# A change to a kernel

A Trainium2 kernel in raw Bass. Each change is traced through the code before it is run; then its result is given, and at the end why.

## The inputs

The reference program's inputs, by name, type and shape:

~~~text
x: float32 [32, 56, 128]
ctx_1024: float32 [32, 1500, 128]
L0_attn_Wq: float32 [128, 128]
L0_attn_Wk: float32 [128, 128]
L0_attn_Wv: float32 [128, 128]
L0_attn_Wa: float32 [128, 16]
L0_attn_Wg: float32 [128, 128]
L0_attn_Wo: float32 [128, 128]
L0_attn_A_log: float32 [16]
L0_attn_dt_bias: float32 [16]
L0_attn_rms_w: float32 [8]
L0_xattn_Wq: float32 [128, 128]
L0_xattn_bq: float32 [128]
L0_xattn_Wk: float32 [128, 128]
L0_xattn_bk: float32 [128]
L0_xattn_Wv: float32 [128, 128]
L0_xattn_bv: float32 [128]
L0_ffn_Wr: float32 [8, 128]
L0_ffn_Wg: float32 [8, 512, 128]
L0_ffn_Wu: float32 [8, 512, 128]
L0_ffn_Wd: float32 [8, 128, 512]
L1_attn_wq: float32 [128, 128]
L1_attn_wk: float32 [128, 128]
L1_attn_wv: float32 [128, 128]
L1_attn_wo: float32 [128, 128]
L1_xattn_Wq: float32 [128, 128]
L1_xattn_bq: float32 [128]
L1_xattn_Wk: float32 [128, 128]
L1_xattn_bk: float32 [128]
L1_xattn_Wv: float32 [128, 128]
L1_xattn_bv: float32 [128]
L1_xattn_Wo: float32 [128, 128]
L1_xattn_bo: float32 [128]
L1_ffn_router_w: float32 [128, 8]
L1_ffn_w1: float32 [8, 128, 512]
L1_ffn_b1: float32 [8, 512]
L1_ffn_w2: float32 [8, 512, 128]
L1_ffn_b2: float32 [8, 128]
L1_ffn_sw1: float32 [128, 512]
L1_ffn_sb1: float32 [512]
L1_ffn_sw2: float32 [512, 128]
L1_ffn_sb2: float32 [128]
~~~

## The kernel

This version passes the check below. Parts that the changes do not touch are left out, as marked.

~~~python
from contextlib import ExitStack
import numpy as np
import concourse.bass as bass
from concourse import mybir
F32 = mybir.dt.float32
F32R = mybir.dt.float32r
ALU = mybir.AluOpType
ACT = mybir.ActivationFunctionType
AX_X = mybir.AxisListType.X
B, L, D = 32, 56, 128
NT = B * L
S = 1500
H, DH = 16, 8
G, HG = 4, 4
CH = 4
CW = NT // CH
PAIRS = B // 2
ST, SW = 12, S // 12
SB = 500
# ... lines 20 to 65 left out
    return np.concatenate(parts, axis=1), at
def spread(ap, axis, n):
    ap = ap.unsqueeze(axis)
    shape = list(ap.shape)
    shape[axis] = n
    return ap.broadcast_to(shape)
def chunk(t, c):
    return t[:, c * CW:(c + 1) * CW]
class Flow:
    CREDIT = 2
    def __init__(self, sem, per=1):
        self.sem, self.per = sem, per
    def inc(self, instruction):
        instruction.then_inc(self.sem, 1)
    def wait(self, engine, slot, k=None):
        k = self.per if k is None else k
        engine.wait_ge(self.sem, slot * self.per + (self.CREDIT * self.per + k))
def give(engine, *flows):
    for f in flows:
        engine.sem_inc(f.sem, f.CREDIT * f.per)
def rolled(engine, n, slot, lag=None, slot2=None):
# ... lines 87 to 110 left out
class Shared:
    def semaphore(self, name):
        self.semaphores.append(self.nc.alloc_semaphore(name=name))
        return self.semaphores[-1]
def normalize(g, tag):
    nc = g.nc
    with ExitStack() as ctx:
        sem = lambda n: g.semaphore(f"{tag}_{n}")
        sq = ctx.enter_context(nc.sbuf_tensor(f"{tag}_sq", [128, NT], F32))
        sd = ctx.enter_context(nc.sbuf_tensor(f"{tag}_sd", [128, NT], F32))
        centred, squared, var_done, logged, rooted, normed = (
# ... lines 122 to 153 left out
def setup(g):
    nc = g.nc
    with ExitStack() as ctx:
        stream_in, filled = g.semaphore("stream_in"), g.semaphore("filled")
# ... lines 158 to 189 left out
def retention(g):
    nc, c_ = g.nc, g.c
    with ExitStack() as ctx:
        sem = lambda n: g.semaphore(f"ret_{n}")
        sb = lambda n, s, t=F32: ctx.enter_context(nc.sbuf_tensor(f"ret_{n}", s, t))
        qt = sb("qt", [128, NT])
        xk = sb("xk", [128, 2, NT])
        ot = sb("ot", [128, NT])
# ... lines 198 to 201 left out
        projected, squared, summed, rooted, scaled, copied = (
# ... lines 203 to 284 left out
        part = [sb(f"part{u}", [128, 2, 2 * L]) for u in range(2)]
        qb = [sb(f"qb{u}", [128, 2, H, L]) for u in range(2)]
        dm = [sb(f"dm{u}", [128, H, L]) for u in range(2)]
        vs = [sb(f"vs{u}", [128, D]) for u in range(2)]
# ... lines 289 to 292 left out
        parted, spreadq, dmade, v_out, v_copied, d_out, exped, masked, scored, weighed, pved, own, reduced = (
# ... lines 294 to 304 left out
                            t = nc.gpsimd.tensor_tensor(qb[u][:, k], spread(q, 1, H), spread(c_["head_of"], 2, L), ALU.mult)
# ... lines 306 to 321 left out
                            mm = nc.tensor.matmul(g.ps[:, 2 + k, 0:CW], c_["after"], dm[u][:, 8 * k:8 * k + 8, :], start=True, stop=True)
# ... lines 323 to 422 left out
def project_back(g, tag, weight, source, bias=None):
    nc = g.nc
    with ExitStack() as ctx:
        projected, added = (g.semaphore(f"{tag}_{n}") for n in ("projected", "added"))
# ... lines 427 to 442 left out
def context_attention(g):
    nc, c_ = g.nc, g.c
    scale = 1.0 / float(np.float32(D) ** 0.5)
    with ExitStack() as ctx:
        sem = lambda n: g.semaphore(f"ctx_{n}")
        flow = lambda n, per=1: Flow(sem(n), per)
        sb = lambda n, s, t=F32: ctx.enter_context(nc.sbuf_tensor(f"ctx_{n}", s, t))
        qq = sb("qq", [128, 2, NT])
        zt = sb("zt", [128, NT])
        q_out, q_done, k_out, k_done = sem("q_out"), sem("q_done"), sem("k_out"), sem("k_done")
# ... lines 453 to 473 left out
        ct = [sb(f"ct{k}", [128, 3, SB]) for k in range(2)]
        part = [sb(f"part{u}", [128, 2, 2 * L]) for u in range(2)]
# ... lines 476 to 479 left out
        loaded = [sem(f"loaded{w}") for w in range(4)]
        parted, turned, c_copied, scored, peaked, exped, inverted, p_turned, p_copied, pved, divided, z_turned, z_copied = (
            flow(n, k) for n, k in (("parted", 1), ("turned", 6), ("c_copied", 6), ("scored", 1), ("peaked", 3), ("exped", 1),
                                    ("inverted", 1), ("p_turned", 3), ("p_copied", 3), ("pved", 1), ("divided", 1), ("z_turned", 1), ("z_copied", 1)))
        SUMS, TURN = slice(0, 128), slice(128, 256)
        with nc.Block() as block:
# ... lines 486 to 496 left out
            def _(pe):
# ... lines 498 to 509 left out
                def weigh(p, w):
                    z_copied.wait(pe, p - 1)
                    for n in range(3):
                        p_copied.wait(pe, p, n + 1)
                        for t in range(4 * n, 4 * n + 4):
                            for k in range(2):
                                mm = nc.tensor.matmul(g.bank(7)[64 * k:64 * k + L, SUMS], pt[:, t, 64 * k:64 * k + L], cx[w][k][:, t, :],
                                                      start=(t == 0), stop=(t == ST - 1), skip_group_check=True)
                    pved.inc(mm)
# ... lines 519 to 553 left out
            def _(act):
                give(act, c_copied, exped)
                def exponentials(p, u):
# ... lines 557 to 559 left out
                    exped.inc(nc.scalar.activation(pr[u][:].rearrange("p (n s) -> p n s", n=3), g.ps[:, 4:7, 0:SB], ACT.Exp,
                                                   bias=small[:, u, 2:3], scale=scale, accum_out=small[:, u, 3:4]))
# ... lines 562 to 571 left out
            def _(dve):
# ... lines 573 to 592 left out
                def peaks(p, u):
                    scored.wait(dve, p)
                    exped.wait(dve, p - 2)
                    c = g.bank(6)[:, SB + 4:SB + 5]
                    peaked.inc(v.tensor_reduce(small[:, u, 0:1], g.ps[:, 4:7, 0:SB], mybir.AxisListType.XY, ALU.max))
                    peaked.wait(dve, p, 1)
                    peaked.inc(v.tensor_tensor(small[:, u, 1:2], small[:, u, 0:1], c, ALU.add))
                    peaked.wait(dve, p, 2)
                    peaked.inc(v.tensor_scalar(small[:, u, 2:3], c, small[:, u, 1:2], scale, ALU.subtract, ALU.mult))
# ... lines 602 to 619 left out
def choose(g, tag, router, capacity=None):
    nc, c_ = g.nc, g.c
    with ExitStack() as ctx:
        sem = lambda n: g.semaphore(f"{tag}_{n}")
        sb = lambda n: ctx.enter_context(nc.sbuf_tensor(f"{tag}_{n}", [128, TT, E], F32))
        sc, hot1, hot2, rest, tmp, w1, w2, pos1, pos2, scan = (sb(n) for n in ("sc", "hot1", "hot2", "rest", "tmp", "w1", "w2", "pos1", "pos2", "scan"))
        row = ctx.enter_context(nc.sbuf_tensor(f"{tag}_row", [128, 8, TT], F32))
        logits_out, centred, exped, stepped, counted, ready, weights_out, copied, kept = (
# ... lines 628 to 631 left out
        with nc.Block() as block:
# ... lines 633 to 648 left out
            def _(act):
                act.wait_ge(centred, 1)
                nc.scalar.activation(sc[:], tmp[:], ACT.Exp).then_inc(exped, 1)
                act.wait_ge(weights_out, 1)
                for k in range(4):
                    n = min(4, TT - 4 * k) * 128
                    nc.scalar.copy(g.ct[:, k * 512:k * 512 + n], g.bank(5 + k if k < 3 else 0)[0:E, 0:n]).then_inc(copied, 1)
                act.wait_ge(copied, 4)
            @block.sync
            def _(sp):
                sp.wait_ge(copied, 4)
                sp.dma_start(g.ct_dram, g.ct[:]).then_inc(kept, 16)
                sp.wait_ge(kept, 16)
            @block.vector
            def _(dve):
# ... lines 664 to 671 left out
                v.tensor_tensor(tmp[:], tiles(0), wide(0), ALU.subtract).then_inc(centred, 1)
                dve.wait_ge(exped, 1)
# ... lines 674 to 714 left out
                v.tensor_tensor(w1[:], w1[:], wide(5), ALU.mult).then_inc(ready, 1)
def experts_relu(g):
    nc, c_ = g.nc, g.c
    UN = CH * FT
    with ExitStack() as ctx:
        sem = lambda n: g.semaphore(f"ffn_{n}")
        flow = lambda n, per=1: Flow(sem(n), per)
        sb = lambda n, s, t=F32: ctx.enter_context(nc.sbuf_tensor(f"ffn_{n}", s, t))
# ... lines 723 to 727 left out
        loaded = [sem(f"loaded{u}") for u in range(2)]
        zeroed, added = sem("zeroed"), sem("added")
        scaled, up_out, rectified, hidden, down_out = (flow(n, k) for n, k in (
            ("scaled", CH), ("up_out", UN), ("rectified", UN), ("hidden", UN), ("down_out", UN)))
        with nc.Block() as block:
            @block.sync
            def _(sp):
                def slot(e, u, h):
                    down_out.wait(sp, e - 2)
                    sp.dma_start(wg[u][:], g.d["FWgT"][e]).then_inc(loaded[u], 16)
                    sp.dma_start(wu[u][:], g.d["FWuT"][e]).then_inc(loaded[u], 16)
                    sp.dma_start(wd[u][:].rearrange("p (f d) -> p f d", d=D), g.d["FWdT"][e].rearrange("(f p) d -> p f d", p=128)).then_inc(loaded[u], 16)
                    sp.dma_start(cb[u][:], spread(g.ct_dram[e], 0, 128)).then_inc(loaded[u], 16)
                rolled(sp, E, slot)
            @block.tensor
            def _(pe):
# ... lines 744 to 752 left out
                def slot(e, u, h):
                    for j in range(UN):
                        c, f = divmod(j, FT)
                        if j == 0:
                            pe.wait_ge(loaded[u], 64 * h + 64)
# ... lines 758 to 779 left out
            def _(dve):
                nc.vector.memset(zeros[:], 0.0).then_inc(zeroed, 1)
                give(dve, scaled, hidden)
                def slot(e, u, h):
                    dve.wait_ge(loaded[u], 64 * h + 64)
# ... lines 785 to 793 left out
                for c in range(CH):
                    nc.vector.tensor_tensor(chunk(g.xt, c), chunk(g.xt, c), g.bank(c)[:, 0:CW], ALU.add).then_inc(added, 1)
# ... lines 796 to 799 left out
def causal_attention(g):
    nc, c_ = g.nc, g.c
    scale = DH ** -0.5
    with ExitStack() as ctx:
        sem = lambda n: g.semaphore(f"rot_{n}")
        flow = lambda n, per=1: Flow(sem(n), per)
        sb = lambda n, s, t=F32: ctx.enter_context(nc.sbuf_tensor(f"rot_{n}", s, t))
        xq = sb("xq", [128, 2, NT])
        kt, ot = sb("kt", [128, NT]), sb("ot", [128, NT])
        turned = sb("turned", [128, 2, CW])
        qt = xq[:, 1, :]
        q_out, q_read, half, whole, copied = sem("q_out"), sem("q_read"), sem("half"), sem("whole"), sem("copied")
        sums_begun = sem("sums_begun")
        with nc.Block() as block:
            @block.tensor
            def _(pe):
                n = 0
                for c in range(CH):
                    for plain, swapped in (("RwqT", "RwqS"), ("RwkT", "RwkS")):
# ... lines 819 to 821 left out
                        nc.tensor.matmul(g.bank(2 * (n % 2) + 1)[:, 0:CW], g.w[swapped][:], chunk(g.xn, c), start=True, stop=True).then_inc(q_out, 1)
                        n += 1
            @block.scalar
            def _(act):
                nc.scalar.copy(xq[:, 0, :], g.xn[:]).then_inc(copied, 1)
                act.wait_ge(copied, 1)
            @block.vector
            def _(dve):
                n = 0
                for c in range(CH):
                    for to in (qt, kt[:]):
                        dve.wait_ge(q_out, n + 1)
# ... lines 834 to 836 left out
                        nc.vector.tensor_tensor(wide(turned[:, 1, :]), wide(g.bank(2 * (n % 2) + 1)[:, 0:CW]), by("sin"), ALU.mult).then_inc(half, 1)
                        dve.wait_ge(half, n + 1)
                        nc.vector.tensor_tensor(chunk(to, c), turned[:, 0, :], turned[:, 1, :], ALU.add).then_inc(whole, 1)
                        dve.wait_ge(whole, n + 1)
                        n += 1
        part = [sb(f"part{u}", [128, 2, 2 * L]) for u in range(2)]
# ... lines 843 to 845 left out
        vs = [sb(f"vs{u}", [128, 2, D]) for u in range(2)]
# ... lines 847 to 849 left out
        parted, spreadk, v_out, v_copied, scored, hidden, peaked, centred, exped, summed, divided, p_turned, p_copied, pved, own, reduced = (
# ... lines 851 to 853 left out
        padded = sem("padded")
        with nc.Block() as block:
            @block.gpsimd
            def _(pool):
                give(pool, spreadk, centred)
                def slot(p, u, h, scores, weights, sums):
                    if scores:
                        scored.wait(pool, p - 2)
# ... lines 862 to 865 left out
                    if weights:
                        peaked.wait(pool, p - 1)
# ... lines 868 to 871 left out
            def _(pe):
                give(pe, v_out, scored, p_turned, pved)
                def slot(p, u, h, scores, weights, sums):
# ... lines 875 to 891 left out
                    if scores:
                        v_copied.wait(pe, p - 1)
# ... lines 894 to 898 left out
                    if sums:
                        q = p - 2
                        p_copied.wait(pe, q)
                        v_copied.wait(pe, q)
                        own.wait(pe, q - 1)
# ... lines 904 to 914 left out
            def _(act):
                give(act, parted, v_copied, exped, p_copied)
                def slot(p, u, h, scores, weights, sums):
                    if scores:
                        scored.wait(act, p - 2)
                        v_out.wait(act, p - 2)
# ... lines 921 to 930 left out
                    if scores:
                        v_out.wait(act, p)
# ... lines 933 to 936 left out
            def _(dve):
# ... lines 938 to 941 left out
                def slot(p, u, h, scores, weights, sums):
                    if scores:
                        scored.wait(dve, p)
# ... lines 945 to 951 left out
                    if weights:
                        q, a = p - 1, ss[1 - u]
                        exped.wait(dve, q)
                        summed.inc(nc.vector.tensor_reduce(st[:, 1 - u, 1, :], a[:], AX_X, ALU.add))
                        summed.wait(dve, q, 1)
                        summed.inc(nc.vector.reciprocal(st[:, 1 - u, 2, :], st[:, 1 - u, 1, :]))
                        summed.wait(dve, q, 2)
                        p_turned.wait(dve, q - 2)
                        divided.inc(nc.vector.tensor_tensor(pp[1 - u][:, :, 0:L], a[:], spread(st[:, 1 - u, 2, :], 2, L), ALU.mult))
                    if sums:
# ... lines 962 to 964 left out
                        mask = c_["head_in_group"].rearrange("p (n v) -> p v n", v=2)
                        for k in range(2):
                            t = nc.vector.tensor_tensor(om[:, k], g.ps[:, 6:8, k * 2 * L:(k + 1) * 2 * L].rearrange("p v (n i) -> p v n i", i=L),
                                                        spread(mask, 3, L), ALU.mult)
                        own.inc(t)
                        own.wait(dve, q)
                        reduced.inc(nc.vector.tensor_reduce(ot[:, bass.ds(q * (2 * L), 2 * L)].rearrange("p (k i) -> p k i", k=2),
                                                            om[:].rearrange("p k v n i -> p k i (v n)"), AX_X, ALU.add))
                staged(dve, PAIRS, slot)
                reduced.wait(dve, PAIRS - 1)
        project_back(g, "roto", g.w["RwoT"][:], ot[:])
def head_attention(g):
    nc, c_ = g.nc, g.c
# ... lines 978 to 984 stand in the diff
        sb = lambda n, s, t=F32: ctx.enter_context(nc.sbuf_tensor(f"hat_{n}", s, t))
# ... lines 986 to 1023 stand in the diff
                        k_low.wait(sp, q)
                        scored.wait(sp, q - 2)
                        for n, part in enumerate((kh[1 - u], kl, kh[1 - u])):
                            for j in range(G):
                                sp.dma_start(k3[1 - u][32 * n:32 * n + 32, j, :].bitcast(F32), part[32 * j:32 * j + 32, :].bitcast(F32)).then_inc(placed[1 - u], 16)
# ... lines 1029 to 1049 stand in the diff
                        picked.wait(pe, q - 1)
                        v_copied.wait(pe, q)
                    for n, w in ((0, 3), (3, 1)):
# ... lines 1053 to 1124 stand in the diff
                for c in range(CH):
                    for n in range(2):
                        mm = nc.tensor.matmul(g.bank(c)[:, 0:CW], g.w[f"HWo{n}"][:], chunk(ot[:, n, :], c), start=(n == 0), stop=(n == 1))
                    mm.then_inc(projected, 1)
# ... lines 1129 to 1154 stand in the diff
                                    act.wait_ge(placed[u], 12 * 16 * h)
                            k_out.wait(act, p, n + 1)
                            k_high.inc(nc.scalar.activation(kh[u][:, n * SB:(n + 1) * SB], g.bank(MISC)[:, 0:SB], ACT.Identity, bias=g.w["Hbk"][:, 0:1]))
                            k_low.wait(act, p - 1, n + 1)
                            k_full.inc(nc.scalar.activation(kf[:, n * SB:(n + 1) * SB], g.bank(MISC)[:, 0:SB], ACT.Identity, bias=g.w["Hbk"][:, 0:1]))
# ... lines 1160 to 1183 stand in the diff
                            cols = slice(n * SB, (n + 1) * SB)
                            k_high.wait(pool, p, n + 1)
                            k_full.wait(pool, p, n + 1)
                            k_low.inc(nc.gpsimd.tensor_tensor(kl[:, cols], kf[:, cols], kh[u][:, cols].bitcast(F32), ALU.subtract))
                staged(pool, B, slot)
# ... lines 1189 to 1200 stand in the diff
                    own.inc(v.tensor_tensor(om[:], g.bank(PV)[:, 0:3 * L].rearrange("p (h i) -> p h i", h=3),
                                            spread(c_["head_of_three"], 2, L), ALU.mult))
                    own.wait(dve, q)
                    normed.wait(dve, q - 1)
# ... lines 1205 to 1261 stand in the diff
                normed.wait(dve, B - 1)
                for c in range(CH):
                    for n in range(2):
                        t = v.tensor_scalar(chunk(ot[:, n, :], c), chunk(ot[:, n, :], c), g.w["Hbv2"][:, n:n + 1], None, ALU.add)
                    t.then_inc(biased, 1)
                for c in range(CH):
                    dve.wait_ge(projected, c + 1)
                    x = chunk(g.xt, c)
                    v.scalar_tensor_tensor(out=x, in0=g.bank(c)[:, 0:CW], scalar=g.w["Hbo"][:, 0:1], in1=x, op0=ALU.add, op1=ALU.add).then_inc(added, 1)
                dve.wait_ge(added, CH)
def staged(engine, n, slot):
    slot(0, 0, 0, True, False, False)
    slot(1, 1, 0, True, True, False)
# ... lines 1275 to 1281 left out
def experts_silu(g):
    nc, c_ = g.nc, g.c
    UN = CH * FT
    N = E + 1
    with ExitStack() as ctx:
        sem = lambda n: g.semaphore(f"moe_{n}")
        flow = lambda n, per=1: Flow(sem(n), per)
        sb = lambda n, s, t=F32: ctx.enter_context(nc.sbuf_tensor(f"moe_{n}", s, t))
# ... lines 1290 to 1294 left out
        loaded = [sem(f"loaded{u}") for u in range(2)]
        tenthed, kept, weights_in, added = sem("tenthed"), sem("kept"), sem("weights_in"), sem("added")
        up_out, rectified, hidden, down_out = (flow(n, UN) for n in ("up_out", "rectified", "hidden", "down_out"))
        with nc.Block() as block:
            @block.sync
            def _(sp):
                sp.wait_ge(tenthed, 1)
                sp.dma_start(g.ct9_dram[E:N], tenth[:]).then_inc(kept, 16)
                sp.dma_start(g.ct9_dram[0:E], g.ct[:]).then_inc(kept, 16)
                sp.wait_ge(kept, 32)
                sp.dma_start(cts[:], g.ct9_dram).then_inc(weights_in, 16)
                def slot(e, u, h):
                    down_out.wait(sp, e - 2)
                    sp.dma_start(w1[u][:], g.d["Mw1"][e]).then_inc(loaded[u], 16)
                    sp.dma_start(w2[u][:].rearrange("p (f d) -> p f d", d=D), g.d["Mw2"][e].rearrange("(f p) d -> p f d", p=128)).then_inc(loaded[u], 16)
                    sp.dma_start(b1[u][:], g.d["Mb1"][e]).then_inc(loaded[u], 16)
                    sp.dma_start(cb[u][:], spread(g.ct9_dram[e], 0, 128)).then_inc(loaded[u], 16)
                rolled(sp, N, slot)
            @block.tensor
            def _(pe):
# ... lines 1315 to 1323 left out
                def slot(e, u, h):
                    for j in range(UN):
                        c, f = divmod(j, FT)
                        if j == 0:
                            pe.wait_ge(loaded[u], 64 * h + 64)
# ... lines 1329 to 1338 left out
            def _(act):
                give(act, rectified)
                def slot(e, u, h):
                    act.wait_ge(loaded[u], 64 * h + 64)
# ... lines 1343 to 1348 left out
            def _(dve):
                nc.vector.memset(tenth[:], 0.1).then_inc(tenthed, 1)
                give(dve, hidden)
                def slot(e, u, h):
                    dve.wait_ge(loaded[u], 64 * h + 64)
# ... lines 1354 to 1359 left out
                for c in range(CH):
                    nc.vector.tensor_tensor(chunk(g.xt, c), chunk(g.xt, c), g.bank(c)[:, 0:CW], ALU.add).then_inc(added, 1)
# ... lines 1362 to 1364 left out
    experts_silu(g)
def padded_heads(a):
    out = np.zeros((2, G, 32, a.shape[1]), a.dtype)
    by_head = a.reshape(G, HG, DH, a.shape[1])
    for i in range(3):
        out[0, :, 9 * i:9 * i + DH] = by_head[:, i]
    out[1, :, 0:DH] = by_head[:, 3]
    return out.reshape(2, 128, a.shape[1])
SMALL = {
    "Wq": ("L0_attn_Wq", lambda a: a), "Wk": ("L0_attn_Wk", lambda a: a), "Wv": ("L0_attn_Wv", lambda a: a),
    "Wa": ("L0_attn_Wa", lambda a: a), "Wg": ("L0_attn_Wg", lambda a: a), "Wo": ("L0_attn_Wo", lambda a: a),
    "A_log": ("L0_attn_A_log", lambda a: np.tile(a, (128, 1))), "dt_bias": ("L0_attn_dt_bias", lambda a: np.tile(a, (128, 1))),
    "FWrT": ("L0_ffn_Wr", lambda a: a.T), "Rrouter": ("L1_ffn_router_w", lambda a: a),
# ... lines 1378 to 1385 stand in the diff
    "HWo0": ("L1_xattn_Wo", lambda a: padded_heads(a.T)[0]), "HWo1": ("L1_xattn_Wo", lambda a: padded_heads(a.T)[1]),
    "Hbo": ("L1_xattn_bo", lambda a: a[:, None]),
    "XWq": ("L0_xattn_Wq", lambda a: a), "XWkT": ("L0_xattn_Wk", lambda a: a.T), "XWv": ("L0_xattn_Wv", lambda a: a),
    "Xbq": ("L0_xattn_bq", lambda a: a[:, None]), "Xbk": ("L0_xattn_bk", lambda a: a[:, None]), "Xbv": ("L0_xattn_bv", lambda a: a[:, None]),
    "rms_w": ("L0_attn_rms_w", lambda a: np.tile(a, H)[:, None]),
}
def layouts(inputs):
    x = {"xT": inputs["x"].reshape(NT, D).T, "consts": constants()[0], "ctx": inputs["ctx_1024"],
         "FWgT": inputs["L0_ffn_Wg"].transpose(0, 2, 1), "FWuT": inputs["L0_ffn_Wu"].transpose(0, 2, 1),
         "FWdT": inputs["L0_ffn_Wd"].transpose(0, 2, 1), "ctxT": inputs["ctx_1024"].transpose(0, 2, 1),
         "Mw1": np.concatenate([inputs["L1_ffn_w1"], inputs["L1_ffn_sw1"][None]]),
         "Mw2": np.concatenate([inputs["L1_ffn_w2"], inputs["L1_ffn_sw2"][None]]),
         "Mb1": np.concatenate([inputs["L1_ffn_b1"], inputs["L1_ffn_sb1"][None]]).reshape(E + 1, FT, 128).transpose(0, 2, 1),
# ... lines 1399 to 1402 left out
def decoder(nc, d, out, upto=99):
    g = Shared()
    g.nc, g.d, g.small = nc, d, list(SMALL) + ["Mb2"]
    with ExitStack() as ctx:
        g.semaphores = []
        sb = lambda n, s, t=F32: ctx.enter_context(nc.sbuf_tensor(n, s, t))
        g.xt, g.xn = sb("xt", [128, NT]), sb("xn", [128, NT])
# ... lines 1410 to 1414 left out
        g.ps = ctx.enter_context(nc.psum_tensor("banks", [128, 8, 512], F32))
        g.bank = lambda k: g.ps[:, k, :]
        g.ct = sb("ct", [E, NT])
# ... lines 1418 to 1446 left out
~~~

## The check

Each version is built for the chip and then run in the instruction-level simulator with its race detector on. The run must end, and the outputs must be finite and agree with the reference within bounds. A version can fail by a data race, a semaphore race, a deadlock, NaN or inf, wrong values, a read of memory that it has not written, or a refusal by the build. The simulator fills memory that was never written with NaN and refuses most reads of bytes that still belong to an earlier tile. The race detector takes semaphore waits and drains, with what follows from them, as order. Queue order serves between TensorE's matmuls and transposes, except in the row-tile case below; on another engine it does not order a compute instruction's write after an earlier compute instruction's read, whatever the distance. It also counts as data races, when nothing orders them, two engines on one PSUM bank and 32-partition quadrant, reads included; two matmuls from different row tiles of one tiling mode into one bank and quadrant; and two Pool instructions in which different Q7 cores both read or both write the same 16 partitions, the cores being counted from each operand's start partition. A wait on an engine's compute instruction covers its earlier compute instructions. Most reads of SBUF or PSUM bytes last written under another tensor's name are refused, padding included.

## Change 1, to the kernel above

~~~diff
--- before.py
+++ after.py
@@ -978,7 +978,11 @@
     scale = DH ** -0.5
     QW = HG * L
     V9 = DH + 1
-    PEAKS = 2 * G * 3
+    ROWS = H * L // 128
+    PEAKS = ROWS * 3
+    IT = ST // 2
+    AT = [5, 4, 4, 4, 4, 0]
+    BEFORE = [sum(AT[:i]) for i in range(IT)]
     with ExitStack() as ctx:
         sem = lambda n: g.semaphore(f"hat_{n}")
         flow = lambda n, per=1: Flow(sem(n), per)
@@ -986,38 +990,45 @@
         ct = [sb(f"ct{u}", [128, S]) for u in range(2)]
         kf, kl = sb("kf", [128, S]), sb("kl", [128, S], F32R)
         kh = [sb(f"kh{u}", [128, S], F32R) for u in range(2)]
-        qn = sb("qn", [128, L], F32R)
-        qm = [sb(f"qm{u}", [128, HG, L], F32R) for u in range(2)]
+        qm = [sb(f"qm{u}", [128, H, L], F32R) for u in range(2)]
         k3 = [sb(f"k3{u}", [128, G, S], F32R) for u in range(2)]
         q3 = [sb(f"q3{u}", [128, G, QW], F32R) for u in range(2)]
-        qf, qs = sb("qf", [96, G, L]), sb("qs", [96, G, L], F32R)
+        qs = sb("qs", [96, G, NT])
         vs = [sb(f"vs{u}", [SW, ST, H, V9]) for u in range(2)]
-        pb = [sb(f"pb{k}", [SW, H * L]) for k in range(3)]
-        tops, top = sb("tops", [128, 2 * G, 3]), sb("top", [128, 2 * G])
+        pb = [sb(f"pb{k}", [SW, H * L]) for k in range(4)]
+        tops, top = sb("tops", [128, ROWS, 3]), sb("top", [128, ROWS])
         om, on, rc = sb("om", [128, 3, L]), sb("on", [128, 2, L]), sb("rc", [128, 2, L])
         ot = sb("ot", [128, 2, NT])
         loaded, placed = ([sem(f"{n}{u}") for u in range(2)] for n in ("loaded", "placed"))
-        (n_out, n_copied, n_spread, k_full, v_out, v_copied, q_out, q_split, q_spread, peak_out, peaked, topped, top_out, shifted, k_out, k_high, k_low,
+        (qm_made, k_full, v_out, v_copied, q_spread, peak_out, peaked, topped, top_out, shifted, k_out, k_high, k_low,
          scored, exped, summed, own, picked, sum_out, inverted, normed) = (flow(n, k) for n, k in (
-            ("n_out", 1), ("n_copied", 1), ("n_spread", 1), ("k_full", 3),
-            ("v_out", 3), ("v_copied", 3), ("q_out", 1), ("q_split", 3), ("q_spread", 1), ("peak_out", PEAKS), ("peaked", PEAKS),
+            ("qm_made", 1), ("k_full", 3), ("v_out", 3), ("v_copied", 3), ("q_spread", 1), ("peak_out", PEAKS), ("peaked", PEAKS),
             ("topped", 1), ("top_out", 1), ("shifted", 1), ("k_out", 3), ("k_high", 3), ("k_low", 3),
             ("scored", ST), ("exped", ST), ("summed", ST), ("own", 1), ("picked", 2), ("sum_out", 1), ("inverted", 1), ("normed", 1)))
         projected, filled, added, biased = sem("projected"), sem("filled"), sem("added"), sem("biased")
+        q_out, q_full, q_high, q_low, q_in = (sem(n) for n in ("q_out", "q_full", "q_high", "q_low", "q_in"))
         MISC, PV, PK, LAST = 7, 6, 4, 5
-        NEXT, SUMS = G * L, G * L + L
-        V_AT, Q_AT, K_AT = 1, 5, 7
-        AT = [2, 3, 3, 3, 2, 1, 2, 3, 3, 2, 0, 0]
-        BEFORE = [sum(AT[:t]) for t in range(ST)]
-        peak_of = lambda m: (m % G, (m // G) % 2, m // (2 * G))
+        qh, ql = ot[:, 0, :].bitcast(F32R), ot[:, 1, :]
+        peak_of = lambda m: (m % ROWS, m // ROWS)
+        from_third = lambda p: not isinstance(p, int) or p >= 3
         with nc.Block() as block:
             @block.sync
             def _(sp):
+                def spread_queries():
+                    for n, part in enumerate((g.xn, g.xn, ql)):
+                        if n == 0:
+                            sp.wait_ge(q_full, CH)
+                        if n == 2:
+                            sp.wait_ge(q_low, CH)
+                        for j in range(G):
+                            sp.dma_start(qs[32 * n:32 * n + 32, j, :], part[32 * j:32 * j + 32, :]).then_inc(q_in, 16)
                 def slot(p, u, h, keys, maxima, sums):
                     if keys:
                         v_out.wait(sp, p - 2)
                         k_out.wait(sp, p - 2)
                         sp.dma_start(ct[u][:], g.d["ctxT"][p]).then_inc(loaded[u], 16)
+                    if isinstance(p, int) and p == 1:
+                        spread_queries()
                     if maxima:
                         q = p - 1
                         k_high.wait(sp, q)
@@ -1029,21 +1040,22 @@
                 staged(sp, B, slot)
             @block.tensor
             def _(pe):
-                give(pe, n_out, v_out, q_out, peak_out, top_out, k_out, scored, summed, sum_out)
-                pe.wait_ge(filled, 7)
+                give(pe, v_out, peak_out, top_out, k_out, scored, summed, sum_out)
+                for c in range(CH):
+                    nc.tensor.matmul(g.bank(c)[:, 0:CW], g.w["HWqT"][:], chunk(g.xn, c), start=True, stop=True).then_inc(q_out, 1)
                 def sum_weights(q):
                     picked.wait(pe, q)
-                    normed.wait(pe, q - 1)
-                    nc.tensor.matmul(g.bank(MISC)[:, SUMS:SUMS + L], c_["spread_sum"], on[:, 0, :], start=True, stop=True)
-                    sum_out.inc(nc.tensor.matmul(g.bank(MISC)[:, SUMS + L:SUMS + 2 * L], c_["spread_sum4"], on[:, 1, :], start=True, stop=True))
+                    inverted.wait(pe, q - 1)
+                    nc.tensor.matmul(g.bank(MISC)[:, 0:L], c_["spread_sum"], on[:, 0, :], start=True, stop=True)
+                    sum_out.inc(nc.tensor.matmul(g.bank(MISC)[:, L:2 * L], c_["spread_sum4"], on[:, 1, :], start=True, stop=True))
                 def peaks(q, u, m0, n):
                     for m in range(m0, m0 + n):
-                        peaked.wait(pe, *((q, m - 1) if m >= 2 else (q - 1, PEAKS - 1 + m)))
+                        peaked.wait(pe, *((q, m - 1) if m >= 2 else (q - 1, PEAKS)))
                         if m == 1:
                             shifted.wait(pe, q - 1)
-                        j, r, c = peak_of(m)
-                        peak_out.inc(nc.tensor.matmul(g.bank(PK + m % 2)[0:2 * L, 0:SB], qm[1 - u][32 * j:32 * j + 32, 2 * r:2 * r + 2, :],
-                                                      kh[1 - u][32 * j:32 * j + 32, c * SB:(c + 1) * SB], start=True, stop=True))
+                        r, c = peak_of(m)
+                        peak_out.inc(nc.tensor.matmul(g.bank(PK + m % 2)[:, 0:SB], qm[u][:].rearrange("p h i -> p (h i)")[:, r * 128:r * 128 + 128],
+                                                      kh[u][:, c * SB:(c + 1) * SB], start=True, stop=True))
                 def weigh(q, u, t):
                     exped.wait(pe, q, t + 1)
                     if t == 0:
@@ -1053,72 +1065,72 @@
                         for j in range(G):
                             mm = nc.tensor.matmul(g.bank(PV)[32 * j:32 * j + V9 * w, n * L:(n + w) * L],
                                                   vs[u][:, t, HG * j + n:HG * j + n + w, :].rearrange("p h e -> p (h e)"),
-                                                  pb[t % 3][:, (HG * j + n) * L:(HG * j + n + w) * L],
+                                                  pb[t % 4][:, (HG * j + n) * L:(HG * j + n + w) * L],
                                                   start=(t == 0 and n == 0), stop=(t == ST - 1), skip_group_check=True)
                     summed.inc(mm)
+                def score(q, u, t):
+                    exped.wait(pe, *((q, t - 1) if t >= 2 else (q - 1, ST - 1 + t)))
+                    for j in range(G):
+                        mm = nc.tensor.matmul(g.bank(2 * (t % 2) + j // 2)[0:SW, (j % 2) * QW:(j % 2 + 1) * QW],
+                                              k3[u][:, j, t * SW:(t + 1) * SW], q3[u][:, j, :], start=True, stop=True)
+                    scored.inc(mm)
+                def values(q, u, n):
+                    if n == 0:
+                        k_full.wait(pe, q)
+                    else:
+                        v_copied.wait(pe, q, n)
+                    for i in range(4 * n, 4 * n + 4):
+                        mm = nc.tensor.matmul(g.bank(MISC)[0:SW, (i % 4) * D:(i % 4 + 1) * D], ct[u][:, i * SW:(i + 1) * SW],
+                                              g.w["HWvT"][:], start=True, stop=True)
+                    v_out.inc(mm)
+                def some_keys(p, u, h, n):
+                    if n == 0:
+                        pe.wait_ge(loaded[u], 16 * h + 16)
+                        v_copied.wait(pe, p - 1)
+                        inverted.wait(pe, p - 3)
+                    else:
+                        k_full.wait(pe, p, n)
+                    k_out.inc(nc.tensor.matmul(g.bank(MISC)[:, 0:SB], g.w["HWkT"][:], ct[u][:, n * SB:(n + 1) * SB], start=True, stop=True))
                 def slot(p, u, h, keys, maxima, sums):
-                    for t in range(ST):
+                    for i in range(IT):
                         if sums:
                             q = p - 2
-                            if t == 0:
+                            if i == 0:
+                                if isinstance(p, int) and p == 2:
+                                    pe.wait_ge(filled, 7)
                                 q_spread.wait(pe, q)
                                 shifted.wait(pe, q)
                                 pe.wait_ge(placed[u], 12 * 16 * h)
-                            exped.wait(pe, *((q, t - 1) if t >= 2 else (q - 1, ST - 1 + t)))
-                            for j in range(G):
-                                mm = nc.tensor.matmul(g.bank(2 * (t % 2) + j // 2)[0:SW, (j % 2) * QW:(j % 2 + 1) * QW],
-                                                      k3[u][:, j, t * SW:(t + 1) * SW], q3[u][:, j, :], start=True, stop=True)
-                            scored.inc(mm)
+                            score(q, u, 2 * i)
+                            score(q, u, 2 * i + 1)
+                            if i == 0 and from_third(p):
+                                weigh(p - 3, 1 - u, ST - 2)
+                                weigh(p - 3, 1 - u, ST - 1)
                         if maxima:
-                            if t == 0:
-                                n_spread.wait(pe, p - 1)
+                            if i == 0:
+                                qm_made.wait(pe, p - 1)
                                 k_high.wait(pe, p - 1)
-                            peaks(p - 1, u, BEFORE[t], min(2, AT[t]))
-                        if maxima and 0 <= t - V_AT < 3:
-                            n = t - V_AT
-                            if n == 0:
-                                k_full.wait(pe, p - 1)
-                            else:
-                                v_copied.wait(pe, p - 1, n)
-                            for i in range(4 * n, 4 * n + 4):
-                                mm = nc.tensor.matmul(g.bank(MISC)[0:SW, (i % 4) * D:(i % 4 + 1) * D], ct[1 - u][:, i * SW:(i + 1) * SW],
-                                                      g.w["HWvT"][:], start=True, stop=True)
-                            v_out.inc(mm)
-                        if t == Q_AT:
+                            if i == IT - 1:
+                                topped.wait(pe, p - 1)
+                                top_out.inc(nc.tensor.matmul(g.bank(LAST)[96:96 + ROWS, 0:128], top[:], c_["minus_ident"], start=True, stop=True))
+                            peaks(p - 1, 1 - u, BEFORE[i], min(2, AT[i]))
+                            if i < 3:
+                                values(p - 1, 1 - u, i)
+                        if keys and i >= 3 and i < IT - 1:
+                            some_keys(p, u, h, i - 3)
+                        if maxima:
+                            peaks(p - 1, 1 - u, BEFORE[i] + min(2, AT[i]), AT[i] - min(2, AT[i]))
+                        if sums and i >= 1:
+                            weigh(p - 2, u, 2 * i - 2)
+                            weigh(p - 2, u, 2 * i - 1)
+                        if keys and i == IT - 1:
+                            some_keys(p, u, h, i - 3)
+                        if i == 2 and sums and from_third(p):
                             if maxima:
-                                v_copied.wait(pe, p - 1, 3)
-                                for j in range(G):
-                                    mm = nc.tensor.matmul(g.bank(MISC)[0:96, j * L:(j + 1) * L], g.w["HWq3"][:, 96 * j:96 * j + 96],
-                                                          g.xn[:, bass.ds((p - 1) * L, L)], start=True, stop=True)
-                                q_out.inc(mm)
-                            if keys:
-                                n_out.inc(nc.tensor.matmul(g.bank(MISC)[:, NEXT:NEXT + L], g.w["HWqT"][:], g.xn[:, bass.ds(p * L, L)],
-                                                           start=True, stop=True))
-                            if sums and (not isinstance(p, int) or p >= 3):
-                                sum_weights(p - 3)
-                        if keys and 0 <= t - K_AT < 3:
-                            n = t - K_AT
-                            if n == 0:
-                                pe.wait_ge(loaded[u], 16 * h + 16)
-                                q_split.wait(pe, p - 1, 1)
-                                n_copied.wait(pe, p)
-                                normed.wait(pe, p - 3)
-                            else:
-                                k_full.wait(pe, p, n)
-                            k_out.inc(nc.tensor.matmul(g.bank(MISC)[:, 0:SB], g.w["HWkT"][:], ct[u][:, n * SB:(n + 1) * SB], start=True, stop=True))
-                        if maxima and t == 10:
-                            topped.wait(pe, p - 1)
-                            top_out.inc(nc.tensor.matmul(g.bank(LAST)[96:96 + 2 * G, 0:2 * L], top[0:2 * L, :], c_["minus_ident"][0:2 * L, 0:2 * L],
-                                                         start=True, stop=True))
-                        if maxima:
-                            peaks(p - 1, u, BEFORE[t] + min(2, AT[t]), AT[t] - min(2, AT[t]))
-                        if t == 0 and sums and (not isinstance(p, int) or p >= 3):
-                            weigh(p - 3, 1 - u, ST - 1)
-                        if t == 2 and sums:
-                            weigh(p - 2, u, 0)
-                        if t >= 2 and sums:
-                            weigh(p - 2, u, t - 1)
+                                v_copied.wait(pe, p - 1)
+                            sum_weights(p - 3)
                 staged(pe, B, slot)
+                weigh(B - 1, 1, ST - 2)
                 weigh(B - 1, 1, ST - 1)
                 sum_weights(B - 1)
                 pe.wait_ge(biased, CH)
@@ -1129,26 +1141,26 @@
             @block.scalar
             def _(act):
                 give(act, v_copied, k_full, k_high, exped)
+                for c in range(CH):
+                    act.wait_ge(q_out, c + 1)
+                    nc.scalar.activation(chunk(qh, c), g.bank(c)[:, 0:CW], ACT.Identity, bias=g.w["Hbq"][:, 0:1]).then_inc(q_high, 1)
                 def slot(p, u, h, keys, maxima, sums):
-                    for t in range(ST):
+                    for i in range(IT):
                         if sums:
                             q = p - 2
-                            scored.wait(act, q, t + 1)
-                            summed.wait(act, *((q, t - 2) if t >= 3 else (q - 1, ST - 2 + t)))
-                            exped.inc(nc.scalar.activation(pb[t % 3][:].rearrange("p (n i) -> p n i", n=2), g.ps[0:SW, 2 * (t % 2):2 * (t % 2) + 2, 0:2 * QW],
-                                                           ACT.Exp, scale=scale))
-                        if maxima and 0 <= t - V_AT < 3:
-                            n = t - V_AT
-                            v_out.wait(act, p - 1, n + 1)
-                            if n == 0:
+                            for t in (2 * i, 2 * i + 1):
+                                scored.wait(act, q, t + 1)
+                                summed.wait(act, *((q, t - 3) if t >= 4 else (q - 1, ST - 3 + t)))
+                                exped.inc(nc.scalar.activation(pb[t % 4][:].rearrange("p (n i) -> p n i", n=2), g.ps[0:SW, 2 * (t % 2):2 * (t % 2) + 2, 0:2 * QW],
+                                                               ACT.Exp, scale=scale))
+                        if maxima and i < 3:
+                            v_out.wait(act, p - 1, i + 1)
+                            if i == 0:
                                 summed.wait(act, p - 3)
-                            v_copied.inc(nc.scalar.copy(vs[1 - u][:, 4 * n:4 * n + 4, :, 0:DH],
+                            v_copied.inc(nc.scalar.copy(vs[1 - u][:, 4 * i:4 * i + 4, :, 0:DH],
                                                         g.bank(MISC)[0:SW, :].rearrange("p (t h e) -> p t h e", t=4, e=DH)))
-                        if maxima and t == Q_AT:
-                            q_split.wait(act, p - 1, 1)
-                            q_split.inc(nc.scalar.copy(qs[:], qf[:]))
-                        if keys and 0 <= t - K_AT < 3:
-                            n = t - K_AT
+                        if keys and i >= 3:
+                            n = i - 3
                             if n == 0:
                                 peak_out.wait(act, p - 2)
                                 if not isinstance(p, int) or p >= 2:
@@ -1160,24 +1172,21 @@
                 staged(act, B, slot)
             @block.gpsimd
             def _(pool):
-                give(pool, q_spread, n_spread, k_low)
-                pool.wait_ge(filled, 7)
+                give(pool, q_spread, qm_made, k_low)
+                pool.wait_ge(q_full, CH)
                 def slot(p, u, h, keys, maxima, sums):
                     if maxima:
                         q = p - 1
-                        q_split.wait(pool, q, 2)
-                        k_low.wait(pool, q)
-                        q_split.inc(nc.gpsimd.tensor_tensor(qs[64:96], qf[64:96], qs[64:96].bitcast(F32), ALU.subtract))
-                        q_split.wait(pool, q)
+                        if isinstance(p, int) and p == 1:
+                            pool.wait_ge(q_in, 12 * 16)
                         scored.wait(pool, q - 2)
                         for j in range(G):
-                            t = nc.gpsimd.tensor_tensor(q3[1 - u][0:96, j, :].rearrange("p (h i) -> p h i", h=HG), spread(qs[:, j, :], 1, HG),
+                            t = nc.gpsimd.tensor_tensor(q3[1 - u][0:96, j, :].rearrange("p (h i) -> p h i", h=HG), spread(qs[:, j, bass.ds(q * L, L)], 1, HG),
                                                         spread(c_["head_in_group"][0:96], 2, L), ALU.mult)
                         q_spread.inc(t)
                     if keys:
-                        n_copied.wait(pool, p)
                         peak_out.wait(pool, p - 2)
-                        n_spread.inc(nc.gpsimd.tensor_tensor(qm[u][:], spread(qn[:], 1, HG), spread(c_["head_in_group"], 2, L), ALU.mult))
+                        qm_made.inc(nc.gpsimd.tensor_tensor(qm[u][:], spread(g.xn[:, bass.ds(p * L, L)], 1, H), spread(c_["head_of"], 2, L), ALU.mult))
                         if not isinstance(p, int) or p >= 1:
                             pool.wait_ge(placed[1 - u], 12 * 16 * (h + u))
                         for n in range(3):
@@ -1189,12 +1198,18 @@
             @block.vector
             def _(dve):
                 v = nc.vector
+                for c in range(CH):
+                    dve.wait_ge(q_out, c + 1)
+                    v.tensor_scalar(chunk(g.xn, c), g.bank(c)[:, 0:CW], g.w["Hbq"][:, 0:1], None, ALU.add).then_inc(q_full, 1)
+                for c in range(CH):
+                    dve.wait_ge(q_full, c + 1)
+                    dve.wait_ge(q_high, c + 1)
+                    v.tensor_tensor(chunk(ql, c), chunk(g.xn, c), chunk(qh, c).bitcast(F32), ALU.subtract).then_inc(q_low, 1)
                 v.memset(g.bank(PV), 0.0).then_inc(filled, 1)
                 for u in range(2):
-                    v.memset(k3[u][96:128].bitcast(F32), 1.0).then_inc(filled, 1)
                     v.memset(q3[u][96:128].bitcast(F32), 0.0).then_inc(filled, 1)
                     v.memset(vs[u][:, :, :, DH:V9], 1.0).then_inc(filled, 1)
-                dve.wait_ge(filled, 7)
+                    v.memset(k3[u][96:128].bitcast(F32), 1.0).then_inc(filled, 1)
                 def pick(q):
                     summed.wait(dve, q)
                     picked.wait(dve, q - 1)
@@ -1205,57 +1220,39 @@
                     picked.inc(v.tensor_reduce(on[:, 0, :], om[:].rearrange("p h i -> p i h"), AX_X, ALU.add))
                     picked.inc(v.tensor_copy(on[:, 1, :], g.bank(PV)[:, 3 * L:4 * L]))
                 def divide(q):
+                    if isinstance(q, int) and q == 0:
+                        dve.wait_ge(q_in, 12 * 16)
                     sum_out.wait(dve, q)
-                    inverted.inc(v.reciprocal(rc[:], g.bank(MISC)[:, SUMS:SUMS + 2 * L].rearrange("p (n i) -> p n i", n=2)))
+                    inverted.inc(v.reciprocal(rc[:], g.bank(MISC)[:, 0:2 * L].rearrange("p (n i) -> p n i", n=2)))
                     inverted.wait(dve, q)
                     normed.inc(v.tensor_tensor(ot[:, :, bass.ds(q * L, L)], on[:], rc[:], ALU.mult))
-                give(dve, n_copied, q_split, peaked, topped, shifted, own, picked, inverted, normed)
+                give(dve, peaked, topped, shifted, own, picked, inverted, normed)
                 def slot(p, u, h, keys, maxima, sums):
-                    def from_queries():
-                        older = sums and (not isinstance(p, int) or p >= 3)
-                        if maxima:
-                            q_out.wait(dve, p - 1)
-                        if keys:
-                            n_out.wait(dve, p)
-                        if older:
-                            sum_out.wait(dve, p - 3)
+                    if sums and from_third(p):
+                        pick(p - 3)
+                    for i in range(IT):
                         if maxima:
                             q = p - 1
-                            q_spread.wait(dve, q - 1)
-                            q_split.inc(v.tensor_tensor(qf[:], g.bank(MISC)[0:96, 0:G * L].rearrange("p (g i) -> p g i", g=G),
-                                                        spread(g.w["Hbq3"][0:96, :], 2, L), ALU.add))
-                        if keys:
-                            n_spread.wait(dve, p - 1)
-                            n_copied.inc(v.tensor_scalar(qn[:], g.bank(MISC)[:, NEXT:NEXT + L], g.w["Hbq"][:, 0:1], None, ALU.add))
-                        if older:
+                            for m in range(BEFORE[i], BEFORE[i] + AT[i]):
+                                peak_out.wait(dve, q, m + 1)
+                                if m == 0:
+                                    topped.wait(dve, q - 1)
+                                r, n = peak_of(m)
+                                peaked.inc(v.tensor_reduce(tops[:, r, n:n + 1], g.bank(PK + m % 2)[:, 0:SB], AX_X, ALU.max))
+                        if i == 2 and sums and from_third(p):
                             divide(p - 3)
-                    if not maxima:
-                        if sums:
-                            pick(p - 3)
-                        from_queries()
-                    for m in range(PEAKS if maxima else 0):
-                        if m == 2 and sums and (not isinstance(p, int) or p >= 3):
-                            pick(p - 3)
-                        if m == BEFORE[Q_AT + 1]:
-                            from_queries()
-                        q = p - 1
-                        peak_out.wait(dve, q, m + 1)
-                        if m == 0:
-                            topped.wait(dve, q - 1)
-                        j, r, n = peak_of(m)
-                        peaked.inc(v.tensor_reduce(tops[0:2 * L, 2 * j + r, n:n + 1], g.bank(PK + m % 2)[0:2 * L, 0:SB], AX_X, ALU.max))
                     if maxima:
                         q = p - 1
                         peaked.wait(dve, q)
                         top_out.wait(dve, q - 1)
-                        topped.inc(v.tensor_reduce(top[0:2 * L, :], tops[0:2 * L], AX_X, ALU.max))
-                    if maxima:
-                        q = p - 1
+                        topped.inc(v.tensor_reduce(top[:], tops[:], AX_X, ALU.max))
                         top_out.wait(dve, q)
                         scored.wait(dve, q - 2)
-                        shifted.inc(v.tensor_tensor(q3[1 - u][96:96 + 2 * G].rearrange("p g (c i) -> p (g c) i", c=2),
-                                                    spread(g.bank(LAST)[96:96 + 2 * G, 0:2 * L], 1, 2 * G),
-                                                    spread(c_["own_chunk"][96:96 + 2 * G], 2, 2 * L), ALU.mult))
+                        if isinstance(q, int) and q <= 1:
+                            dve.wait_ge(filled, 7)
+                        shifted.inc(v.tensor_tensor(q3[1 - u][96:96 + ROWS].rearrange("p g c -> p (g c)").rearrange("p (r x) -> p r x", r=ROWS),
+                                                    spread(g.bank(LAST)[96:96 + ROWS, 0:128], 1, ROWS),
+                                                    spread(c_["own_chunk"][96:96 + ROWS, 0:ROWS], 2, 128), ALU.mult))
                 staged(dve, B, slot)
                 pick(B - 1)
                 divide(B - 1)
@@ -1378,8 +1375,6 @@
     "RwqT": ("L1_attn_wq", lambda a: a.T), "RwqS": ("L1_attn_wq", lambda a: a.T),
     "RwkT": ("L1_attn_wk", lambda a: a.T), "RwkS": ("L1_attn_wk", lambda a: a.T),
     "RwvT": ("L1_attn_wv", lambda a: a.T), "RwoT": ("L1_attn_wo", lambda a: a.T),
-    "HWq3": ("L1_xattn_Wq", lambda a: np.repeat(a.T.reshape(D, G, 1, 32), 3, axis=2).reshape(D, G * 96)),
-    "Hbq3": ("L1_xattn_bq", lambda a: np.tile(a.reshape(G, 32).T, (4, 1))),
     "HWqT": ("L1_xattn_Wq", lambda a: a.T), "Hbq": ("L1_xattn_bq", lambda a: a[:, None]),
     "HWkT": ("L1_xattn_Wk", lambda a: a.T), "Hbk": ("L1_xattn_bk", lambda a: a[:, None]), "HWvT": ("L1_xattn_Wv", lambda a: a.T),
     "Hbv2": ("L1_xattn_bv", lambda a: padded_heads(a[:, None])[:, :, 0].T),
~~~

### Trace

1. The diff, hunk by hunk.
 - Constants: `ROWS = H * L // 128` = 7, `PEAKS` = 21, `IT` = 6, `AT`, `BEFORE`.
 - Buffers: `qn` and `qf` go, `qm` becomes [128,16,56], `qs` becomes [96,4,1792], `pb` has four slots, and `tops`/`top` have 7 columns. New semaphores are `qm_made`, `q_full`, `q_high`, `q_low`, `q_in`; `q_out`, a flow before, becomes a plain semaphore. `qh` and `ql` are views of `ot`.
 - SP: `spread_queries` issues 12 DMAs into `qs` at p = 1.
 - PE: four query matmuls into banks 0..3, then a slot of six double steps using banks 0-3, 4/5, 6 and 7.
 - ACT: an opening loop reads banks 0..3 into `qh`. The slot then handles two exponentials per step.
 - Pool: `q3` is made from `qs`, and `qm` from `g.xn`.
 - DVE: an opening loop reads banks 0..3 into `g.xn`, and a second makes `ql`. The `filled` wait moves, and the peak reductions cover 128 rows.
 - `SMALL`: `HWq3` and `Hbq3` are removed.

2. Peak arithmetic. `AT` sums to 5+4+4+4+4+0 = 21 and `BEFORE` = [0,5,9,13,17,21], so every m is issued once. `peak_of(20)` = (6, 2), so the column slices are 768:896 of `qm` and 1000:1500 of `kh`. The output is [128,500] in bank 4 or 5, which is 2000 bytes and fits one bank. The bounds hold.

3. Reuse of banks 4 and 5. For m >= 2, `peaked.wait(pe, q, m - 1)` covers the reduction of m-2 on the same bank. For m = 0 and 1 the wait is on all 21 reductions of q-1, and m = 1 also has `shifted.wait(pe, q - 1)`, which covers the DVE read of bank 5 for the top. `top_out` follows `topped`, which follows `peaked.wait(dve, q)`. These accesses are ordered.

4. Shift operands. `top[:]` is [128,7] and the identity slice is [128,128], giving a 7 x 128 output at partition 96. `q3[1 - u][96:103]` flattened has 4*224 = 896 = 7*128 elements. Peak row h*56+i equals the flat position g*224 + (h in group)*56 + i, so each maximum meets its own score column. `own_chunk` had 8 columns over 8 rows before, and the 7 x 7 corner is taken. The shapes agree; the table's contents are in a left-out part.

5. Opening of the block, in real numbers. PE runs
 `nc.tensor.matmul(g.bank(c)[:, 0:CW], g.w["HWqT"][:], chunk(g.xn, c), start=True, stop=True).then_inc(q_out, 1)`, so after c = 0 `q_out` is 1 and bank 0 holds 128 x 448 values.
 ACT runs `act.wait_ge(q_out, c + 1)` and then `nc.scalar.activation(chunk(qh, c), g.bank(c)[:, 0:CW], ...)`.
 DVE runs `dve.wait_ge(q_out, c + 1)` and then `v.tensor_scalar(chunk(g.xn, c), g.bank(c)[:, 0:CW], ...)`.
 Question: what orders ACT's read of bank 0 against DVE's read of bank 0?

6. Following step 5. Both engines are released by the same event, `q_out` reaching 1. ACT increments `q_high`, but DVE waits on `q_high` only in its second loop, after all four of its bank reads. DVE increments `q_full`, and ACT has no wait on `q_full`. No other wait stands between `give(act, ...)` and the ACT loop, or between `v = nc.vector` and the DVE loop, and those lines are printed in full. So for each of c = 0..3 both engines read all four quadrants of the same bank with no order between them.
 The Trainium skill's PSUM page says two engines on one bank and quadrant collide even when both only read, and that ScalarE-read with VectorE-read raised the error in measurement. The check likewise counts reads. This suspicion does not close: it is a bank conflict.

7. Overwriting of `g.xn`. DVE writes chunk c after `q_out` reaches c+1, so PE's read of that chunk is complete, and later PE reads touch other chunks. Pool waits `q_full` for CH = 4 before reading `g.xn`. SP waits for `q_full` at n = 0. This is ordered.

8. `qh`, `ql` and `qs`. `ql` is formed after `q_full` and `q_high` for its chunk. SP's third part waits `q_low` for 4. Pool waits `q_in` for 192 at p = 1, and there are 3*4 = 12 DMAs of 16. DVE overwrites `ot` in `divide(0)` only after `q_in` reaches 192. The q3 rows meet k3 rows as q with k high, q with k low, and q low with k high, so the arithmetic is sound.

9. Banks 0..3 taken over by scores. The first `score` is at p = 2 and follows `q_spread.wait(pe, 0)`. Pool reached that through `q_in`, hence `q_low`, hence `q_high` and `q_full`. Both opening readers are finished by then. This access is ordered.

10. `filled`. The increments are 1 + 2*3 = 7. PE waits for 7 at p = 2, before its first `score` and `weigh`. DVE waits for 7 before `shifted` for q = 0 and 1, so its memset of `q3[96:128]` precedes its write there. The rule `p >= 3` beside `isinstance` in the passing code already needs p = 2 to be a Python integer, since `sum_weights(-1)` would otherwise run. The count closes.

11. A middle trip, looking for a cycle. At i = 0 PE issues scores 0 and 1 and the last two weighings of p-3, so DVE's `pick` can finish before it serves peaks 0..4. At i = 1 PE weighs t = 0,1, so ACT's t = 5 at i = 2, which needs `summed` at 2, is released. At i = 2 PE issues peaks 9..12 and then `sum_weights`; DVE does its 13th peak and then `divide`. At i = 3 `some_keys` waits `inverted` of p-3, which is that divide. For t = 4 onward, `pb[t % 4]` is rewritten only after `summed` reaches t-3, covering the weighing of t-4. No cycle appears.

12. Bank 7. Values are copied out by ACT before the sums (`v_copied.wait(pe, p - 1)`), the sums are read before the next keys (`inverted`), and the next values wait for `k_full`. Under the diff this holds.

13. Space. `qs` grows by 27,776 bytes per partition, `qm` by 5,376 and `pb` by 3,584, against small removals. The total needs global tensors in left-out lines and cannot be formed, so a refusal for space remains possible but unsupported.

14. Weighing. The one fault found is in step 6: ScalarE and VectorE read banks 0..3 in the same quadrants, both released only by `q_out`. It is met at the start of the block and depends on no unseen line. Ordering through `q_high` comes only after the reads. The forecast is a data race of the PSUM bank kind, with a space refusal as the remote alternative.

Verdict before the run: it fails with a data race (chance of passing: 6 in 100).

### Result

The version failed with a data race.

~~~text
PsumBankConflict: PSUM bank conflict (core 0): Activation READ(banks) and the earlier DVE READ(banks) both use PSUM bank 0, partitions 0-31, and nothing orders them: the earlier instruction is DVE instruction #652 and engine Activation is only synchronized with DVE instructions through #651.
Prior Instruction I-7532 : DVE TensorScalarPtr wait:S[hat_q_out]>=1 out=[dt.float32@xn_set:[[1792, 128], [1, 448]]] in=[dt.float32@banks_set:[[4096, 128], [1, 448]], dt.float32@w_Hbq_set:[[1, 128], [1, 1]]] op0=AluOpType.add reverse0=False op1=AluOpType.bypass reverse1=False apply_transpose=False is_tensor_scalar_addr=False is_scalar_tensor_tensor=False is_tensor_tensor_scan=False negate_second_output=False  update:S[hat_q_full]++1
Current Instruction I-6842 : ACT Activation wait:S[hat_q_out]>=1 out=[dt.float32r@hat_ot_set:[[3584, 128], [1, 448]]] in=[dt.float32@banks_set:[[4096, 128], [1, 448]], dt.float32@w_Hbq_set:[[1, 128], [1, 1]], 1, 0] func=ActivationFunctionType.Identity  update:S[hat_q_high]++1
~~~

## Trying a fix

Step 6 found it: DVE `TensorScalarPtr` I-7532 and Activation I-6842 both wait only for `hat_q_out` >= 1 and read `banks`, bank 0, partitions 0-31. Activation is synchronized only through DVE #651, not #652. Waiting on `q_full`, already counted per chunk, orders all four banks.

~~~diff
--- before.py
+++ after.py
@@ -1143,5 +1143,5 @@
                 give(act, v_copied, k_full, k_high, exped)
                 for c in range(CH):
-                    act.wait_ge(q_out, c + 1)
+                    act.wait_ge(q_full, c + 1)
                     nc.scalar.activation(chunk(qh, c), g.bank(c)[:, 0:CW], ACT.Identity, bias=g.w["Hbq"][:, 0:1]).then_inc(q_high, 1)
                 def slot(p, u, h, keys, maxima, sums):
~~~

Activation reads bank c only after DVE has finished it, and `q_full` itself follows `q_out`, so the matmul stays ordered too. DVE's first loop never waits for `q_high`, so no cycle forms, and no count changes. DVE may read bank c + 1 meanwhile, a different bank. Remaining risks are a hidden fault in the rebuilt slots, the left-out contents of `own_chunk`, and the numerical bounds; the trace's checks of the bank hand-overs make these less likely. Chance of passing: 85 in 100.

The patched version passed the check.

The pass confirms that `q_full` orders the two readers of banks 0 to 3 and that no second fault showed in the simulator; a chip was not tried. The patch cures the fault. ACT still takes the query from PSUM and DVE may work on the next bank meanwhile; only the overlap of both engines on one bank is given up, which the rule forbids.

## Why change 1 failed

The deciding rule is the check's: two engines on one PSUM bank and 32-partition quadrant conflict, reads included. The Trainium skill's PSUM page agrees. Before the change the query products lay in bank 7 and only DVE read them there; ACT made its part with `nc.scalar.copy(qs[:], qf[:])` from SBUF, after `q_split`.

On a chip. Harm would come where the reads overlap: the page reports a ScalarE read with a VectorE read raising `PSUM_COLLISION` and colliding readers mostly getting wrong data. This kernel on a chip: not run.

The trace in hindsight. Step 6 decided it, and it holds. The growth sums in step 13 recount correctly: 27,776, 5,376 and 3,584 bytes. Step 10 infers from a guard that p = 2 is a Python integer, because the rest of `staged` is left out. The patched version leaves those parts as they were, and it was built and ran to the end, so the doubt over space in step 13 is settled and step 11's finding of no cycle is borne out in the simulator. Step 14 named no second fault apart from the unsupported space refusal.

To carry over. When a change makes ScalarE and VectorE both read a matmul output in the same PSUM bank and quadrant, check that waits, direct or through other engines, order one read after the other's completion. A wait of each on the matmul's semaphore alone does not, and two reads collide too.
